# A change to a kernel

A Trainium2 kernel in Tile for eight cores. Each change is traced through the code before it is run; then its result is given, and at the end why.

## The inputs

From the reference program:

~~~python
kernel_name = 'mk_xattn_ffn_d2_seqx_r8_789dbe'
~~~

The reference program's inputs, by name, type and shape, before any split over the cores:

~~~text
x: bfloat16 [64, 64, 128]
ctx_1024: bfloat16 [64, 64, 128]
L0_xattn_Wq: bfloat16 [128, 128]
L0_xattn_bq: bfloat16 [128]
L0_xattn_Wk: bfloat16 [128, 128]
L0_xattn_bk: bfloat16 [128]
L0_xattn_Wv: bfloat16 [128, 128]
L0_xattn_bv: bfloat16 [128]
L0_xattn_Wo: bfloat16 [128, 128]
L0_xattn_bo: bfloat16 [128]
L0_ffn_router_w: bfloat16 [128, 16]
L0_ffn_gate_w: bfloat16 [16, 128, 128]
L0_ffn_up_w: bfloat16 [16, 128, 128]
L0_ffn_down_w: bfloat16 [16, 128, 128]
L1_xattn_Wq: bfloat16 [128, 1024]
L1_xattn_bq: bfloat16 [1024]
L1_xattn_Wk: bfloat16 [128, 1024]
L1_xattn_bk: bfloat16 [1024]
L1_xattn_Wv: bfloat16 [128, 1024]
L1_xattn_bv: bfloat16 [1024]
L1_xattn_Wo: bfloat16 [1024, 128]
L1_xattn_bo: bfloat16 [128]
L1_ffn_w1: bfloat16 [512, 128]
L1_ffn_w2: bfloat16 [128, 512]
~~~

## The kernel

This version passes the check below.

~~~python
import numpy as np
import concourse.bass as bass
from concourse.masks import make_identity
from concourse import mybir
F32 = mybir.dt.float32
F16 = mybir.dt.float16
BF16 = mybir.dt.bfloat16
U32 = mybir.dt.uint32
ALU = mybir.AluOpType
AF = mybir.ActivationFunctionType
AX = mybir.AxisListType
BATCH = ("core_a", "core_b", "hbm")
GROUPS = [list(range(8))]
ENGS = {
    mybir.EngineType.PE,
    mybir.EngineType.Activation,
    mybir.EngineType.DVE,
    mybir.EngineType.Pool,
    mybir.EngineType.SP,
}
def input_shard_spec():
    return {"x": (BATCH, None, None), "ctx_1024": (BATCH, None, None)}
def kernel(tc, ins, outs):
    nc = tc.nc
    V, S, G, T = nc.vector, nc.scalar, nc.gpsimd, nc.tensor
    out = outs[0]
    ident = np.eye(128, dtype=np.float32)
    tri = np.triu(np.ones((128, 128), np.float32), 1)
    cst = np.concatenate([ident, -ident, tri, np.ones((128, 128), np.float32)], axis=1)
    hm = np.zeros((128, 4), np.float32)
    hm[np.arange(128), (np.arange(128) // 8) % 4] = 1.0
    io = np.tile(np.arange(16, dtype=np.float32)[None], (128, 1))
    cst32 = np.concatenate([hm, io], axis=1)
    low = np.tril(np.ones((8, 8), np.float32), -1)
    d_cst = nc.inline_tensor(cst.astype(np.float16), name="cst16")
    d_cst32 = nc.inline_tensor(cst32, name="cst32")
    d_low = nc.inline_tensor(low, name="clow")
    d_w = nc.dram_tensor("d_wT", [16, 512], F16)
    with (
        tc.sbuf_pool(name="wp", bufs=1) as wp,
        tc.sbuf_pool(name="ap", bufs=1) as ap,
        tc.sbuf_pool(name="sc", bufs=3) as sc,
        tc.psum_pool(name="ps", bufs=1) as ps,
        tc.manual_schedule(engines=ENGS),
    ):
        NB = {"sp": 3, "tp": 2, "ac": 3}
        def bank(tag, dt=F32, shape=None):
            return ps.tile(shape or [128, 512], dt, tag=tag, name=tag, bufs=NB[tag])
        def load(eng, name, shape, ap_in, dt=BF16):
            t = wp.tile(shape, dt, name="w_" + name)
            eng.dma_start(out=t[:], in_=ap_in)
            return t
        SP, AQ = nc.sync, nc.scalar
        x_sb = load(SP, "x", [128, 4, 128], ins["x"][:, :, :].flatten_outer_dims().rearrange("(i p) d -> p i d", p=128))
        ctx_sb = load(AQ, "ctx", [128, 4, 128], ins["ctx_1024"][:, :, :].flatten_outer_dims().rearrange("(i p) d -> p i d", p=128))
        c16 = load(SP, "c16", [128, 512], d_cst[:, :], F16)
        w0k = load(AQ, "0k", [128, 128], ins["L0_xattn_Wk"][:, :])
        w0q = load(SP, "0q", [128, 128], ins["L0_xattn_Wq"][:, :])
        w0v = load(AQ, "0v", [128, 128], ins["L0_xattn_Wv"][:, :])
        bvec = wp.tile([128, 3], BF16, name="bvec")
        for n, k in ((1, "L0_xattn_bk"), (0, "L0_xattn_bq"), (2, "L0_xattn_bv")):
            SP.dma_start(out=bvec[:, n : n + 1], in_=ins[k][:].rearrange("(p o) -> p o", o=1))
        c32 = load(SP, "c32", [128, 20], d_cst32[:, :], F32)
        w1k = load(SP, "1k", [128, 1024], ins["L1_xattn_Wk"][:, :])
        b1k = load(SP, "b1k", [128, 8], ins["L1_xattn_bk"][:].rearrange("(a p) -> p a", p=128))
        bo_b = wp.tile([128, 2, 128], BF16, name="bo_b")
        SP.dma_start(out=bo_b[:, 0, :], in_=ins["L0_xattn_bo"][:].partition_broadcast(128))
        w0o = load(SP, "0o", [128, 128], ins["L0_xattn_Wo"][:, :])
        w1v = load(SP, "1v", [128, 1024], ins["L1_xattn_Wv"][:, :])
        bv_b = load(SP, "bvb", [128, 1024], ins["L1_xattn_bv"][:].partition_broadcast(128))
        w_r = load(SP, "r", [128, 16], ins["L0_ffn_router_w"][:, :])
        w_g = load(SP, "g", [128, 16, 128], ins["L0_ffn_gate_w"][:, :, :].rearrange("e d h -> d e h"))
        w_u = load(SP, "u", [128, 16, 128], ins["L0_ffn_up_w"][:, :, :].rearrange("e d h -> d e h"))
        SP.dma_start(out=bo_b[:, 1, :], in_=ins["L1_xattn_bo"][:].partition_broadcast(128))
        pid = nc.sync.partition_id()
        low_b = load(SP, "low", [128, 8], d_low[bass.ds(pid, 1), :].to_broadcast([128, 8]), F32)
        f1 = load(SP, "f1", [128, 4, 128], ins["L1_ffn_w1"][:, :].rearrange("(a p) d -> p a d", p=128))
        f2 = load(SP, "f2", [128, 512], ins["L1_ffn_w2"][:, :])
        w_d = load(SP, "d", [128, 16, 128], ins["L0_ffn_down_w"][:, :, :].rearrange("e h d -> h e d"))
        w1q = load(SP, "1q", [128, 1024], ins["L1_xattn_Wq"][:, :])
        w1o = load(SP, "1o", [128, 8, 128], ins["L1_xattn_Wo"][:, :].rearrange("(a p) d -> p a d", p=128))
        id16, nid16, tri16, one16 = (c16[:, n * 128 : n * 128 + 128] for n in range(4))
        hmask = c32[:, 0:4]
        iota16 = c32[:, 4:20]
        warm = wp.tile([128, 512], BF16, name="warm")
        V.memset(warm[:], 0.0)
        idb = wp.tile([128, 128], BF16, name="idb")
        make_identity(nc, idb[:])
        S.preload_act_table_set("natural_log_exp_and_others")
        eps = wp.tile([128, 1], F32, name="eps")
        G.memset(eps[:], 1e-5)
        nmag = wp.tile([128, 1], F32, name="nmag")
        G.memset(nmag[:], -1536.0)
        zero16 = wp.tile([1, 640], F16, name="zero16")
        G.memset(zero16[:], 0.0)
        ones32 = wp.tile([128, 128], F32, name="ones32")
        G.memset(ones32[:], 1.0)
        qTm = ap.tile([128, 4, 512], F16, name="qTm")
        G.memset(qTm[:], 0.0)
        vbd = ap.tile([128, 8, 16, 9], F16, name="vbd")
        G.memset(vbd[:], 0.0)
        for par in range(2):
            G.memset(vbd[par * 64 : par * 64 + 64, :, par::2, 8:9], 1.0)
        K1 = ap.tile([128, 2, 8, 512], F16, name="K1")
        G.memset(K1[:, 1, :, :], 0.0)
        def mm(out_, lhsT, rhs, start=True, stop=True):
            return T.matmul(out_, lhsT=lhsT, rhs=rhs, start=start, stop=stop, skip_group_check=True)
        def warmup(n, tag):
            wu = bank(tag)
            for _ in range(n):
                mm(wu[:], warm[:, 0:128], warm[:])
        def ln_stats(src, tag, sel):
            n = len(sel)
            st = sc.tile([128, n, 6], F32, name="st")
            mv = ap.tile([128, n, 2], F32, name="mv_" + tag)
            for k, i in enumerate(sel):
                V.bn_stats(out=st[:, k, :], in_=src[:, i, :])
            for k, i in enumerate(sel):
                V.bn_aggr(out=mv[:, k, :], in_=st[:, k, :])
            rs = ap.tile([128, n], F32, name="rs_" + tag)
            S.activation(rs[:], mv[:, :, 1], AF.Ln, bias=eps[:, 0:1])
            S.activation(rs[:], rs[:], AF.Exp, scale=-0.5)
            return mv, rs
        def ln_norm(src, dst, mv, rs, sel):
            for k, i in enumerate(sel):
                V.tensor_scalar(dst[:, i, :], src[:, i, :], mv[:, k, 0:1], rs[:, k : k + 1], op0=ALU.subtract, op1=ALU.mult)
        def transp(tag, src, sel, idt, dt):
            pt = bank(tag, dt)
            for k, i in enumerate(sel):
                T.transpose(pt[:, k * 128 : (k + 1) * 128], src[:, i, :], idt)
            return pt
        xn = ap.tile([128, 4, 128], F16, name="xn0")
        mvs = [ln_stats(x_sb, "l0a", (0, 1))]
        mvs.append(ln_stats(x_sb, "l0b", (2, 3)))
        qs = wp.tile([128, 3], F32, name="qs")
        ctxT = ap.tile([128, 512], BF16, name="ctxT")
        warmup(9, "sp")
        pt = transp("tp", ctx_sb, range(4), idb[:], BF16)
        S.copy(ctxT[:], pt[:])
        ln_norm(x_sb, xn, *mvs[0], (0, 1))
        ln_norm(x_sb, xn, *mvs[1], (2, 3))
        xnT = ap.tile([128, 512], F16, name="xnT0")
        pt = transp("tp", xn, range(4), id16, F16)
        V.tensor_copy(xnT[:], pt[:])
        V.tensor_copy(qs[:], bvec[:])
        qb = wp.tile([128, 1], F32, name="qb")
        V.tensor_scalar(qb[:], qs[:, 0:1], 1.0 / np.sqrt(8.0), None, op0=ALU.mult)
        kp = bank("sp")
        mm(kp[:], w0k[:], ctxT[:])
        kT = ap.tile([128, 512], F16, name="kT")
        S.activation(kT[:], kp[:], AF.Identity, bias=qs[:, 1:2])
        qp = bank("sp")
        mm(qp[:], w0q[:], xnT[:])
        for r in (0, 2):
            sl = slice(32 * r, 32 * r + 32)
            S.activation(qTm[sl, r, :], qp[sl, :], AF.Identity, bias=qb[sl, 0:1], scale=1.0 / np.sqrt(8.0))
        kTm = ap.tile([128, 8, 4, 64], F16, name="kTm")
        for j in range(4):
            V.tensor_scalar(kTm[:, :, j, :], kT[:].rearrange("p (b k) -> p b k", b=8), hmask[:, j : j + 1], None, op0=ALU.mult)
        for r in (1, 3):
            sl = slice(32 * r, 32 * r + 32)
            V.tensor_scalar(qTm[sl, r, :], qp[sl, :], 1.0 / np.sqrt(8.0), qb[sl, 0:1], op0=ALU.mult, op1=ALU.add)
        xb = ap.tile([128, 4, 128], F32, name="xb")
        G.tensor_tensor(xb[:], x_sb[:], bo_b[:, 0:1, :].to_broadcast([128, 4, 128]), op=ALU.add)
        def vproj(half):
            vp = bank("ac")
            for bb in range(4):
                b = half * 4 + bb
                for par in range(2):
                    mm(vp[par * 64 : par * 64 + 64, bb * 128 : (bb + 1) * 128], ctxT[:, b * 64 : b * 64 + 64], w0v[:])
            v4 = vp[:].rearrange("p (b h two d) -> p b h two d", b=4, two=2, d=8)
            for par in range(2):
                sl = slice(par * 64, par * 64 + 64)
                S.copy(vbd[sl, half * 4 : half * 4 + 4, par::2, 0:8], v4[sl, :, :, par, :])
        kb = wp.tile([128, 8], F32, name="kb")
        V1 = ap.tile([128, 4, 1024], F16, name="V1")
        def cp(eng, o, i_):
            if eng == "a":
                S.copy(o, i_)
            else:
                V.tensor_copy(o, i_)
        def f_K(a, tag, eng):
            pk = bank(tag)
            mm(pk[:], w1k[:, a * 128 : a * 128 + 128], ctxT[:])
            if a == 0:
                V.tensor_copy(kb[:], b1k[:])
            if eng == "a":
                S.activation(K1[:, 0, a, :], pk[:], AF.Identity, bias=kb[:, a : a + 1])
            else:
                V.tensor_scalar(K1[:, 0, a, :], pk[:], kb[:, a : a + 1], None, op0=ALU.add)
            G.tensor_copy(K1[64:128, 1, a, :], K1[64:128, 0, a, :])
            G.memset(K1[64:128, 0, a, :], 0.0)
        def f_V(i, g, tag, eng):
            gs = slice(g * 512, g * 512 + 512)
            pv = bank(tag)
            mm(pv[:], ctxT[:, i * 128 : i * 128 + 128], w1v[:, gs], stop=(eng == "v"))
            if eng == "a":
                mm(pv[:], one16[0:1, :], bv_b[0:1, gs], start=False)
                S.copy(V1[:, i, gs], pv[:])
            else:
                V.tensor_tensor(V1[:, i, gs], pv[:], bv_b[:, gs], op=ALU.add)
        fills = [(f_K, a, "a") for a in range(8)] + [(f_V, n // 2, n % 2, "a") for n in range(8)]
        def fill(tag="ac"):
            if fills:
                f, *a, eng = fills.pop(0)
                f(*a, tag, eng)
        un = [dict() for _ in range(8)]
        def l0_S(n):
            pp, r = divmod(n, 4)
            sp = un[n]["sp"] = bank("sp")
            for p in range(2):
                for bb in range(2):
                    b = (pp * 2 + p) * 2 + bb
                    mm(
                        sp[bb * 64 : bb * 64 + 64, p * 256 : p * 256 + 256],
                        qTm[:, r, b * 64 : b * 64 + 64],
                        kTm[:, b, :, :],
                        start=(p == 0),
                    )
            mx = un[n]["mx"] = sc.tile([128, 8], F16, name="mx0")
            V.tensor_reduce(mx[:], sp[:].rearrange("p (g k) -> p g k", k=64), axis=AX.X, op=ALU.max)
        def l0_M(n):
            sp, mx = un[n]["sp"], un[n]["mx"]
            mm(sp[:], nid16, mx[:].unsqueeze(2).to_broadcast([128, 8, 64]), start=False)
            pe = un[n]["pe"] = sc.tile([128, 512], F16, name="pe0")
            S.activation(pe[:], sp[:], AF.Exp)
        def l0_T(n):
            pe = un[n]["pe"]
            ptp = bank("tp", F16)
            for c in range(4):
                T.transpose(ptp[:, c * 128 : (c + 1) * 128], pe[:, c * 128 : (c + 1) * 128], id16)
            pT = un[n]["pT"] = sc.tile([128, 4, 128], F16, name="pT0")
            V.tensor_copy(pT[:], ptp[:].rearrange("p (c q) -> p c q", c=4))
        def l0_P(n):
            pp, r = divmod(n, 4)
            pT = un[n]["pT"]
            for p in range(2):
                for jj in range(2):
                    for bb in range(2):
                        b = (pp * 2 + p) * 2 + bb
                        h = 4 * r + 2 * jj
                        mm(oall[pp][bb * 64 : bb * 64 + 64, p, h : h + 2, :], pT[:, p * 2 + jj, bb * 64 : bb * 64 + 64], vbd[:, b, h : h + 2, :])
        ctxo = ap.tile([128, 4, 128], F16, name="ctxo")
        ctxoT = ap.tile([128, 512], F16, name="ctxoT")
        x1 = ap.tile([128, 4, 128], F32, name="x1")
        xn2 = ap.tile([128, 4, 128], F16, name="xn2")
        xn2T = ap.tile([128, 512], F16, name="xn2T")
        m8 = ap.tile([128, 4, 8], F32, name="m8")
        i8 = ap.tile([128, 4, 8], U32, name="i8")
        i2 = ap.tile([128, 4, 2], F32, name="i2")
        oh = ap.tile([128, 4, 2, 16], F16, name="oh")
        ex = ap.tile([128, 4, 18], F32, name="ex")
        def chain(pp, tag):
            ts = slice(pp * 2, pp * 2 + 2)
            cs = slice(pp * 256, pp * 256 + 256)
            sel = (pp * 2, pp * 2 + 1)
            rc = sc.tile([128, 2, 16], F32, name="rc0")
            V.reciprocal(rc[:], oall[pp][:, :, :, 8])
            V.tensor_tensor(
                ctxo[:, ts, :].rearrange("p i (h d) -> p i h d", d=8),
                oall[pp][:, :, :, 0:8],
                rc[:].unsqueeze(3).to_broadcast([128, 2, 16, 8]),
                op=ALU.mult,
            )
            yield
            pt = transp(tag, ctxo, sel, id16, F16)
            S.activation(ctxoT[:, cs], pt[:, 0:256], AF.Identity, bias=qs[:, 2:3])
            yield
            ao = bank(tag)
            for k, i in enumerate(sel):
                mm(ao[:, k * 128 : (k + 1) * 128], ctxoT[:, i * 128 : (i + 1) * 128], w0o[:])
            V.tensor_tensor(x1[:, ts, :], ao[:, 0:256].rearrange("p (i d) -> p i d", i=2), xb[:, ts, :], op=ALU.add)
            yield
            mv, rs = ln_stats(x1, f"l1{pp}", sel)
            yield
            ln_norm(x1, xn2, mv, rs, sel)
            yield
            pt = transp(tag, xn2, sel, id16, F16)
            V.tensor_copy(xn2T[:, cs], pt[:, 0:256])
            yield
            lp = bank(tag)
            for k, i in enumerate(sel):
                mm(lp[:, k * 16 : (k + 1) * 16], xn2T[:, i * 128 : (i + 1) * 128], w_r[:])
            lg = lp[:, 0:32].rearrange("p (i e) -> p i e", i=2)
            for k, i in enumerate(sel):
                V.max(m8[:, i, :], lg[:, k, :])
            yield
            V.tensor_tensor(ex[:, ts, 0:16], lg, m8[:, ts, 0:1].to_broadcast([128, 2, 16]), op=ALU.subtract)
            V.tensor_tensor(ex[:, ts, 16:18], m8[:, ts, 0:2], m8[:, ts, 0:1].to_broadcast([128, 2, 2]), op=ALU.subtract)
            S.activation(ex[:, ts, :], ex[:, ts, :], AF.Exp)
            for k, i in enumerate(sel):
                V.max_index(i8[:, i, :], m8[:, i, :], lg[:, k, :])
            V.tensor_copy(i2[:, ts, :], i8[:, ts, 0:2])
            for k in range(2):
                V.tensor_tensor(
                    oh[:, ts, k, :],
                    iota16.unsqueeze(1).to_broadcast([128, 2, 16]),
                    i2[:, ts, k : k + 1].to_broadcast([128, 2, 16]),
                    op=ALU.is_equal,
                )
            yield
        ab = ap.tile([128, 2], F32, name="ab")
        sw = ap.tile([128, 6], F32, name="sw")
        fT = []
        fqs = []
        def fw_abs(n, tag, eng):
            f = f1[:].rearrange("p a d -> p (a d)") if n == 0 else f2[:]
            V.tensor_reduce(ab[:, n : n + 1], f, axis=AX.X, op=ALU.add, apply_absolute_value=True)
        def fw_s(tag, eng):
            pab = bank(tag)
            mm(pab[:, 0:2], ones32[:], ab[:])
            V.tensor_scalar(sw[:, 0:2], pab[:, 0:2], 1.0 / 65536.0, 1e-5, op0=ALU.mult, op1=ALU.max)
            V.tensor_scalar(sw[:, 2:4], sw[:, 0:2], 0.5, None, op0=ALU.mult)
            V.tensor_scalar(sw[:, 4:6], sw[:, 0:2], -0.5, None, op0=ALU.mult)
        def fw_q(n, tag, eng):
            f = f1[:].rearrange("p a d -> p (a d)") if n == 0 else f2[:]
            neg = ap.tile([128, 512], F16, name=f"fneg{n}")
            V.tensor_scalar(neg[:], f, sw[:, 4 + n : 5 + n], None, op0=ALU.is_lt)
            fq = ap.tile([128, 512], F16, name=f"fq{n}")
            V.tensor_scalar(fq[:], f, sw[:, 2 + n : 3 + n], None, op0=ALU.is_gt)
            fqs.append((fq, neg))
        def fw_p(n):
            fq, neg = fqs[n]
            G.tensor_tensor(fq[:], fq[:], neg[:], op=ALU.subtract)
        def fw_T(n, tag, eng):
            fq = fqs[n][0]
            pt = bank(tag, F16)
            for a in range(4):
                T.transpose(pt[:, a * 128 : a * 128 + 128], fq[:, a * 128 : a * 128 + 128], id16)
            t = ap.tile([128, 512], F16, name=f"fT{n}")
            cp(eng, t[:], pt[:])
            fT.append(t)
        vproj(0)
        vproj(1)
        warmup(2, "sp")
        l0_S(0)
        l0_S(1)
        l0_M(0)
        oall = [bank("ac", F32, [128, 2, 16, 9]) for _ in range(2)]
        ch0 = chain(0, "ac")
        for n in range(9):
            if n + 2 < 8:
                l0_S(n + 2)
            if n + 1 < 8:
                l0_M(n + 1)
            if n < 8:
                l0_T(n)
            if 0 <= n - 1 < 8:
                l0_P(n - 1)
            if n >= 5:
                next(ch0, None)
                next(ch0, None)
            else:
                fill()
        ch1 = chain(1, "tp")
        plan = {0: "d", 1: "f", 2: "f", 3: "d", 4: "ff", 5: "f", 6: "s"}
        for k in range(8):
            next(ch1, 0)
            next(ch0, None)
            for c in plan.get(k, ""):
                if c == "f":
                    fill("sp")
                elif c == "d":
                    fw_abs(k // 3, None, None)
                else:
                    fw_s("ac", None)
            if 3 <= k < 7:
                warmup(1, "sp")
        S.preload_act_table_set("silu_and_others")
        cpk = bank("ac")
        for i in range(4):
            mm(cpk[:, 0:32], one16, oh[:, i, :, :], start=(i == 0), stop=(i == 3))
        cnt = ap.tile([128, 32], F32, name="cnt")
        V.tensor_copy(cnt[:], cpk[:, 0:32])
        every = ap.tile([128, 8, 32], F32, name="every")
        with tc.collective(replica_groups=GROUPS, shared_outs=[every[:]], sems=1) as cc:
            (recv,) = cc.sems
            inc = cc.remote_dma_broadcast_einops(every[:], cnt[:], remote_sem=recv, repeat="R p f -> S p R f")
            cc.wait_inc(recv, inc, acquire=[every[:]])
        fw_q(0, None, None)
        fw_q(1, None, None)
        wT = ap.tile([16, 512], F16, name="wT")
        wbs = ap.tile([128, 16, 512], F16, name="wbs")
        def router_pre(st):
            zs = ap.tile([128, 4], F32, name="zs")
            V.tensor_reduce(zs[:], ex[:, :, 0:16], axis=AX.X, op=ALU.add)
            V.reciprocal(zs[:], zs[:])
            w2 = st["w2"] = ap.tile([128, 4, 2], F32, name="w2")
            V.tensor_tensor(w2[:], ex[:, :, 16:18], zs[:].unsqueeze(2).to_broadcast([128, 4, 2]), op=ALU.mult)
            rk = bank("ac")
            for i in range(4):
                dst = rk[:, i * 32 : i * 32 + 32]
                for i2_ in range(i):
                    mm(dst, one16, oh[:, i2_, :, :], start=(i2_ == 0), stop=False)
                mm(dst, tri16, oh[:, i, :, :], start=(i == 0))
            rks = st["rks"] = ap.tile([128, 4, 32], F32, name="rks")
            V.tensor_copy(rks[:], rk[:, 0:128].rearrange("p (i f) -> p i f", i=4))
        def router_post(st):
            rks, w2 = st["rks"], st["w2"]
            G.tensor_tensor(every[:], every[:], low_b[:].unsqueeze(2).to_broadcast([128, 8, 32]), op=ALU.mult)
            base = ap.tile([128, 32], F32, name="base")
            V.tensor_reduce(base[:], every[:].rearrange("p r f -> p f r"), axis=AX.X, op=ALU.add)
            V.tensor_tensor(rks[:], rks[:], base[:].unsqueeze(1).to_broadcast([128, 4, 32]), op=ALU.add)
            kp_ = ap.tile([128, 4, 32], F32, name="kp_")
            V.scalar_tensor_tensor(kp_[:], rks[:], 640.0, oh[:].rearrange("p i k e -> p i (k e)"), op0=ALU.is_lt, op1=ALU.mult)
            for k in range(2):
                V.tensor_tensor(kp_[:, :, k * 16 : k * 16 + 16], kp_[:, :, k * 16 : k * 16 + 16], w2[:, :, k : k + 1].to_broadcast([128, 4, 16]), op=ALU.mult)
            wt = ap.tile([128, 4, 16], F16, name="wt")
            V.tensor_tensor(wt[:], kp_[:, :, 0:16], kp_[:, :, 16:32], op=ALU.add)
            st["wt"] = wt
        def router_T(st):
            wt = st["wt"]
            wtp = bank("ac", F16)
            for i in range(4):
                T.transpose(wtp[0:16, i * 128 : i * 128 + 128], wt[:, i, :], id16)
            V.tensor_copy(wT[:], wtp[0:16, :])
            SP.dma_start(out=d_w[:, :], in_=wT[:])
            for q in range(4):
                SP.dma_start(
                    out=wbs[:, q * 4 : q * 4 + 4, :].rearrange("p e t -> p (e t)"),
                    in_=d_w[q * 4 : q * 4 + 4, :].flatten().partition_broadcast(128),
                )
        hids = []
        def moe_gate(e):
            gp = bank("sp")
            mm(gp[:], w_g[:, e, :], xn2T[:])
            up = bank("tp")
            mm(up[:], w_u[:, e, :], xn2T[:])
            sg = sc.tile([128, 512], F16, name="sg")
            S.activation(sg[:], gp[:], AF.Silu)
            hid = ap.tile([128, 512], F16, name=f"hid{e}")
            if e in (1, 3, 5, 7):
                us = sc.tile([128, 512], F16, name="us")
                S.copy(us[:], up[:])
                G.tensor_tensor(hid[:], us[:], sg[:], op=ALU.mult)
            else:
                V.tensor_tensor(hid[:], up[:], sg[:], op=ALU.mult)
            hids.append(hid)
        rst = {}
        hws = {}
        def moe_w(e, eng):
            hws[e] = ap.tile([128, 512], F16, name=f"hw{e}")
            eng.tensor_tensor(hws[e][:], wbs[:, e, :], hids[e][:], op=ALU.mult)
        def moe_d(e, last=False):
            for i in range(4):
                mm(y[:, i * 128 : (i + 1) * 128], hws[e][:, i * 128 : (i + 1) * 128], w_d[:, e, :], start=False, stop=last)
        y = None
        dn = []
        vw = {8: (6,), 9: (7,), 10: (8,), 11: (9,), 12: (10,), 13: (11, 12), 14: (13,), 15: (14,)}
        for e in range(16):
            if e == 1:
                router_post(rst)
                fw_p(0)
                fw_p(1)
            moe_gate(e)
            if e == 0:
                router_pre(rst)
            if e == 2:
                router_T(rst)
            if e == 7:
                y = bank("ac")
                mm(y[:], zero16[0:1, 0:128], zero16[0:1, 128:640])
            if e in (8, 9):
                fw_T(e - 8, "ac", "a")
            if e not in (1, 2):
                fill("ac")
            for _ in range(2):
                if dn and dn[0][1] <= e - 2:
                    moe_d(dn.pop(0)[0])
            if 7 <= e < 13:
                moe_w(e - 7, G)
                dn.append((e - 7, e))
            for g in vw.get(e, ()):
                moe_w(g, V)
                dn.append((g, e))
        S.preload_act_table_set("natural_log_exp_and_others")
        moe_w(15, V)
        for e in [d[0] for d in dn] + [15]:
            moe_d(e, last=(e == 15))
        x2 = ap.tile([128, 4, 128], F32, name="x2")
        x2b = ap.tile([128, 4, 128], F32, name="x2b")
        xn3 = ap.tile([128, 4, 128], F16, name="xn3")
        xn3T = ap.tile([128, 512], F16, name="xn3T")
        x3 = ap.tile([128, 4, 128], F32, name="x3")
        def pre1_a(pp):
            ts = slice(pp * 2, pp * 2 + 2)
            V.tensor_tensor(x2[:, ts, :], y[:, pp * 256 : pp * 256 + 256].rearrange("p (i d) -> p i d", i=2), x1[:, ts, :], op=ALU.add)
            G.tensor_tensor(x2b[:, ts, :], x2[:, ts, :], bo_b[:, 1:2, :].to_broadcast([128, 2, 128]), op=ALU.add)
            return ln_stats(x2, f"l2{pp}", (pp * 2, pp * 2 + 1))
        def pre1_n(pp, mv, rs):
            ln_norm(x2, xn3, mv, rs, (pp * 2, pp * 2 + 1))
        def pre1_t(pp):
            pt = transp("tp", xn3, (pp * 2, pp * 2 + 1), id16, F16)
            S.copy(xn3T[:, pp * 256 : pp * 256 + 256], pt[:, 0:256])
        qT1 = ap.tile([128, 8, 512], F16, name="qT1")
        def l1_Q(pp, c, eng):
            pq = bank("tp")
            cs = slice(pp * 256, pp * 256 + 256)
            for k in range(2):
                a = c * 2 + k
                mm(pq[:, k * 256 : k * 256 + 256], w1q[:, a * 128 : a * 128 + 128], xn3T[:, cs])
            cp(eng, qT1[:, c * 2 : c * 2 + 2, cs], pq[:].rearrange("p (a t) -> p a t", a=2))
        ul = [dict() for _ in range(8)]
        def l1_S(n):
            i, par = divmod(n, 2)
            sp = ul[n]["sp"] = bank("sp")
            for a in range(8):
                for bb in range(2):
                    b = 2 * i + bb
                    mm(
                        sp[bb * 64 : bb * 64 + 64, a * 64 : a * 64 + 64],
                        K1[:, par, a, b * 64 : b * 64 + 64],
                        qT1[:, a, b * 64 : b * 64 + 64],
                        start=(a == 0),
                    )
            mx = ul[n]["mx"] = sc.tile([128, 8], F16, name="mx1")
            V.tensor_reduce(mx[:], sp[:].rearrange("p (h q) -> p h q", q=64), axis=AX.X, op=ALU.max)
        def l1_M(n):
            sp, mx = ul[n]["sp"], ul[n]["mx"]
            mm(sp[:], nid16, mx[:].unsqueeze(2).to_broadcast([128, 8, 64]), start=False)
            pe = ul[n]["pe"] = sc.tile([128, 8, 64], F16, name="pe1")
            S.activation(pe[:], sp[:].rearrange("p (h q) -> p h q", q=64), AF.Exp)
        def l1_R(n):
            pe = ul[n]["pe"]
            sm = sc.tile([128, 8], F32, name="sm1")
            V.tensor_reduce(sm[:], pe[:], axis=AX.X, op=ALU.add)
            V.tensor_scalar(sm[:], sm[:], 8.0, None, op0=ALU.mult)
            V.reciprocal(sm[:], sm[:])
            pn = ul[n]["pn"] = sc.tile([128, 8, 64], F16, name="pn1")
            G.tensor_tensor(pn[:], pe[:], sm[:].unsqueeze(2).to_broadcast([128, 8, 64]), op=ALU.mult)
        po = {}
        def l1_P(n):
            i, par = divmod(n, 2)
            ps_ = slice(par * 64, par * 64 + 64)
            if par == 0:
                po[i] = (bank("ac"), bank("ac"))
            for a in range(8):
                h = 2 * a + par
                for bb in range(2):
                    sl = slice(bb * 64, bb * 64 + 64)
                    mm(po[i][bb][ps_, a * 64 : a * 64 + 64], V1[sl, i, h * 64 : h * 64 + 64], ul[n]["pn"][sl, a, :])
            if par == 1:
                ot = sc.tile([128, 8, 2, 64], F16, name="ot")
                po[i] += (ot,)
                for bb in range(2):
                    S.copy(ot[:, :, bb, :], po[i][bb][:].rearrange("p (a q) -> p a q", a=8))
        def l1_W(i):
            ot = po[i][2]
            pw = bank("tp")
            for a in range(8):
                mm(pw[:, 0:128], ot[:, a, :, :], w1o[:, a, :], start=(a == 0), stop=(a == 7))
            V.tensor_tensor(x3[:, i, :], pw[:, 0:128], x2b[:, i, :], op=ALU.add)
        xn4 = ap.tile([128, 4, 128], F16, name="xn4")
        am = ap.tile([128, 4], F32, name="am")
        ra = ap.tile([128, 4], F32, name="ra")
        xq = ap.tile([128, 4, 128], F16, name="xq")
        xqT = ap.tile([128, 512], F16, name="xqT")
        am2 = ap.tile([128, 4], F32, name="am2")
        ra2 = ap.tile([128, 4], F32, name="ra2")
        res = ap.tile([128, 4, 128], BF16, name="res")
        def pre(pp):
            sel = (2 * pp, 2 * pp + 1)
            ts = slice(2 * pp, 2 * pp + 2)
            mv, rs = ln_stats(x3, f"l3{pp}", sel)
            yield
            ln_norm(x3, xn4, mv, rs, sel)
            V.tensor_reduce(am[:, ts], xn4[:, ts, :], axis=AX.X, op=ALU.max, apply_absolute_value=True)
            yield
            V.tensor_scalar(am[:, ts], am[:, ts], 1.0 / 127.0, 1e-5 / 127.0, op0=ALU.mult, op1=ALU.max)
            V.reciprocal(ra[:, ts], am[:, ts])
            V.tensor_scalar(am[:, ts], am[:, ts], sw[:, 0:1], None, op0=ALU.mult)
            for i in sel:
                V.tensor_scalar(xq[:, i, :], xn4[:, i, :], ra[:, i : i + 1], 1536.0, op0=ALU.mult, op1=ALU.add)
            yield
            pt = transp("ac", xq, sel, id16, F16)
            V.tensor_scalar(xqT[:, pp * 256 : pp * 256 + 256], pt[:, 0:256], -1536.0, None, op0=ALU.add)
            yield
        warmup(6, "sp")
        st0 = pre1_a(0)
        st1 = pre1_a(1)
        pre1_n(0, *st0)
        pre1_t(0)
        pre1_n(1, *st1)
        warmup(2, "sp")
        for c in range(4):
            l1_Q(0, c, "av"[c % 2])
        pre1_t(1)
        l1_S(0)
        l1_S(1)
        l1_M(0)
        pr0 = pre(0)
        for n in range(11):
            if n + 2 < 8:
                l1_S(n + 2)
            if n + 1 < 8:
                l1_M(n + 1)
            if n < 8:
                l1_R(n)
            if n < 2:
                l1_Q(1, n, "a")
                if n == 1:
                    l1_Q(1, 2, "a")
                    l1_Q(1, 3, "a")
            if 0 <= n - 2 < 8:
                l1_P(n - 2)
            if n >= 4 and n % 2 == 0:
                l1_W((n - 4) // 2)
            if n >= 7:
                next(pr0, None)
        for _ in pr0:
            pass
        for _ in pre(1):
            pass
        S.preload_act_table_set("gelu_and_others")
        ft = [dict() for _ in range(4)]
        def ffn_a(i, tag):
            hp = bank(tag)
            mm(hp[:], xqT[:, i * 128 : i * 128 + 128], fT[0][:])
            hg = ft[i]["hg"] = sc.tile([128, 512], F16, name="hg", bufs=4)
            S.activation(hg[:], hp[:], AF.Gelu, scale=am[:, i : i + 1])
        def ffn_b(i):
            hg = ft[i]["hg"]
            V.tensor_reduce(am2[:, i : i + 1], hg[:], axis=AX.X, op=ALU.max, apply_absolute_value=True)
            V.tensor_scalar(am2[:, i : i + 1], am2[:, i : i + 1], 1.0 / 127.0, 1e-5 / 127.0, op0=ALU.mult, op1=ALU.max)
            V.reciprocal(ra2[:, i : i + 1], am2[:, i : i + 1])
            hq = ft[i]["hq"] = sc.tile([128, 512], F16, name="hq")
            V.tensor_scalar(hq[:], hg[:], ra2[:, i : i + 1], 1536.0, op0=ALU.mult, op1=ALU.add)
            V.tensor_scalar(am2[:, i : i + 1], am2[:, i : i + 1], sw[:, 1:2], None, op0=ALU.mult)
        def ffn_c(i):
            hq = ft[i]["hq"]
            pt = bank("tp", F16)
            for a in range(4):
                T.transpose(pt[:, a * 128 : a * 128 + 128], hq[:, a * 128 : a * 128 + 128], id16)
            hqT = ft[i]["hqT"] = sc.tile([128, 512], F16, name="hqT")
            S.activation(hqT[:], pt[:], AF.Identity, bias=nmag[:, 0:1])
        def ffn_d(i):
            hqT = ft[i]["hqT"]
            po_ = bank("ac")
            for a in range(4):
                mm(po_[:, 0:128], hqT[:, a * 128 : a * 128 + 128], fT[1][:, a * 128 : a * 128 + 128], start=(a == 0), stop=(a == 3))
            V.scalar_tensor_tensor(res[:, i, :], po_[:, 0:128], am2[:, i : i + 1], x3[:, i, :], op0=ALU.mult, op1=ALU.add)
        allr = [ap.tile([128, 8, 128], BF16, name=f"allr{i}") for i in range(4)]
        of = out[:, :, :].flatten_outer_dims().rearrange("(r i p) d -> p r i d", r=8, i=4)
        def gather(i):
            with tc.collective(replica_groups=GROUPS, shared_outs=[allr[i][:]], sems=1) as cc:
                (recv,) = cc.sems
                inc = cc.remote_dma_broadcast_einops(allr[i][:], res[:, i, :], remote_sem=recv, repeat="R p f -> S p R f")
                cc.wait_inc(recv, inc, acquire=[allr[i][:]])
            nc.sync.dma_start(out=of[:, :, i, :], in_=allr[i][:])
        for i in range(4):
            ffn_a(i, "sp" if i < 3 else "ac")
        for i in range(6):
            if i < 4:
                ffn_b(i)
                ffn_c(i)
            if i >= 2:
                ffn_d(i - 2)
                gather(i - 2)
~~~

## The check

Each version is built for the chip and then run in the instruction-level simulator with its race detector on. The run must end, and the outputs must be finite and agree with the reference within bounds. A version can fail by a data race, a semaphore race, a deadlock, NaN or inf, wrong values, a read of memory that it has not written, or a refusal by the build. The simulator fills memory that was never written with NaN and refuses most reads of bytes that still belong to an earlier tile. Tile gives a tile its slot at its first write; tiles of one tag take their slots in the order in which the code first writes them, while other ready work may be reordered; a deadlock over slots is found when the kernel is built. The race detector takes semaphore waits and drains, with what follows from them, as order. Queue order serves between TensorE's matmuls and transposes, except in the row-tile case below; on another engine it does not order a compute instruction's write after an earlier compute instruction's read, whatever the distance. It also counts as data races, when nothing orders them, two engines on one PSUM bank and 32-partition quadrant, reads included; two matmuls from different row tiles of one tiling mode into one bank and quadrant; and two Pool instructions in which different Q7 cores both read or both write the same 16 partitions, the cores being counted from each operand's start partition. A wait on an engine's compute instruction covers its earlier compute instructions. Most reads of SBUF or PSUM bytes last written under another tensor's name are refused, padding included.

## Change 1, to the kernel above

~~~diff
--- before.py
+++ after.py
@@ -35,7 +35,7 @@
     d_cst = nc.inline_tensor(cst.astype(np.float16), name="cst16")
     d_cst32 = nc.inline_tensor(cst32, name="cst32")
     d_low = nc.inline_tensor(low, name="clow")
-    d_w = nc.dram_tensor("d_wT", [16, 512], F16)
+    d_w = nc.dram_tensor("d_wT", [2, 16, 256], F16)
     with (
         tc.sbuf_pool(name="wp", bufs=1) as wp,
         tc.sbuf_pool(name="ap", bufs=1) as ap,
@@ -69,13 +69,13 @@
         w1v = load(SP, "1v", [128, 1024], ins["L1_xattn_Wv"][:, :])
         bv_b = load(SP, "bvb", [128, 1024], ins["L1_xattn_bv"][:].partition_broadcast(128))
         w_r = load(SP, "r", [128, 16], ins["L0_ffn_router_w"][:, :])
+        f1 = load(SP, "f1", [128, 4, 128], ins["L1_ffn_w1"][:, :].rearrange("(a p) d -> p a d", p=128))
+        f2 = load(SP, "f2", [128, 512], ins["L1_ffn_w2"][:, :])
         w_g = load(SP, "g", [128, 16, 128], ins["L0_ffn_gate_w"][:, :, :].rearrange("e d h -> d e h"))
         w_u = load(SP, "u", [128, 16, 128], ins["L0_ffn_up_w"][:, :, :].rearrange("e d h -> d e h"))
         SP.dma_start(out=bo_b[:, 1, :], in_=ins["L1_xattn_bo"][:].partition_broadcast(128))
         pid = nc.sync.partition_id()
         low_b = load(SP, "low", [128, 8], d_low[bass.ds(pid, 1), :].to_broadcast([128, 8]), F32)
-        f1 = load(SP, "f1", [128, 4, 128], ins["L1_ffn_w1"][:, :].rearrange("(a p) d -> p a d", p=128))
-        f2 = load(SP, "f2", [128, 512], ins["L1_ffn_w2"][:, :])
         w_d = load(SP, "d", [128, 16, 128], ins["L0_ffn_down_w"][:, :, :].rearrange("e h d -> h e d"))
         w1q = load(SP, "1q", [128, 1024], ins["L1_xattn_Wq"][:, :])
         w1o = load(SP, "1o", [128, 8, 128], ins["L1_xattn_Wo"][:, :].rearrange("(a p) d -> p a d", p=128))
@@ -93,6 +93,8 @@
         G.memset(nmag[:], -1536.0)
         zero16 = wp.tile([1, 640], F16, name="zero16")
         G.memset(zero16[:], 0.0)
+        mhalf = wp.tile([128, 4], F32, name="mhalf")
+        G.memset(mhalf[:], -0.5)
         ones32 = wp.tile([128, 128], F32, name="ones32")
         G.memset(ones32[:], 1.0)
         qTm = ap.tile([128, 4, 512], F16, name="qTm")
@@ -109,7 +111,7 @@
             wu = bank(tag)
             for _ in range(n):
                 mm(wu[:], warm[:, 0:128], warm[:])
-        def ln_stats(src, tag, sel):
+        def ln_stats(src, tag, sel, on_pool=True):
             n = len(sel)
             st = sc.tile([128, n, 6], F32, name="st")
             mv = ap.tile([128, n, 2], F32, name="mv_" + tag)
@@ -118,8 +120,11 @@
             for k, i in enumerate(sel):
                 V.bn_aggr(out=mv[:, k, :], in_=st[:, k, :])
             rs = ap.tile([128, n], F32, name="rs_" + tag)
-            S.activation(rs[:], mv[:, :, 1], AF.Ln, bias=eps[:, 0:1])
-            S.activation(rs[:], rs[:], AF.Exp, scale=-0.5)
+            if on_pool:
+                G.tensor_scalar(rs[:], mv[:, :, 1], 1e-5, -0.5, op0=ALU.add, op1=ALU.pow)
+            else:
+                S.activation(rs[:], mv[:, :, 1], AF.Ln, bias=eps[:, 0:1])
+                S.activation(rs[:], rs[:], AF.Exp, scale=-0.5)
             return mv, rs
         def ln_norm(src, dst, mv, rs, sel):
             for k, i in enumerate(sel):
@@ -130,8 +135,8 @@
                 T.transpose(pt[:, k * 128 : (k + 1) * 128], src[:, i, :], idt)
             return pt
         xn = ap.tile([128, 4, 128], F16, name="xn0")
-        mvs = [ln_stats(x_sb, "l0a", (0, 1))]
-        mvs.append(ln_stats(x_sb, "l0b", (2, 3)))
+        mvs = [ln_stats(x_sb, "l0a", (0, 1), False)]
+        mvs.append(ln_stats(x_sb, "l0b", (2, 3), False))
         qs = wp.tile([128, 3], F32, name="qs")
         ctxT = ap.tile([128, 512], BF16, name="ctxT")
         warmup(9, "sp")
@@ -199,7 +204,7 @@
                 S.copy(V1[:, i, gs], pv[:])
             else:
                 V.tensor_tensor(V1[:, i, gs], pv[:], bv_b[:, gs], op=ALU.add)
-        fills = [(f_K, a, "a") for a in range(8)] + [(f_V, n // 2, n % 2, "a") for n in range(8)]
+        fills = [(f_K, a, "a") for a in range(8)] + [(f_V, n // 2, n % 2, "a" if n < 1 else "v") for n in range(8)]
         def fill(tag="ac"):
             if fills:
                 f, *a, eng = fills.pop(0)
@@ -287,7 +292,6 @@
             yield
             V.tensor_tensor(ex[:, ts, 0:16], lg, m8[:, ts, 0:1].to_broadcast([128, 2, 16]), op=ALU.subtract)
             V.tensor_tensor(ex[:, ts, 16:18], m8[:, ts, 0:2], m8[:, ts, 0:1].to_broadcast([128, 2, 2]), op=ALU.subtract)
-            S.activation(ex[:, ts, :], ex[:, ts, :], AF.Exp)
             for k, i in enumerate(sel):
                 V.max_index(i8[:, i, :], m8[:, i, :], lg[:, k, :])
             V.tensor_copy(i2[:, ts, :], i8[:, ts, 0:2])
@@ -347,26 +351,63 @@
                 l0_T(n)
             if 0 <= n - 1 < 8:
                 l0_P(n - 1)
+            if n < 5:
+                fill()
+            if n in (1, 2):
+                fw_abs(n - 1, None, None)
+            if n == 3:
+                fw_s("ac", None)
+            if n in (4, 5):
+                fw_q(n - 4, None, None)
+                fw_p(n - 4)
+            if n == 6:
+                S.preload_act_table_set("silu_and_others")
             if n >= 5:
                 next(ch0, None)
                 next(ch0, None)
-            else:
-                fill()
-        ch1 = chain(1, "tp")
-        plan = {0: "d", 1: "f", 2: "f", 3: "d", 4: "ff", 5: "f", 6: "s"}
+        hid = [ap.tile([128, 2, 2, 256], F16, name=f"hid{k}") for k in range(8)]
+        pend = []
+        def gate_pair(hf, ep, pool=False):
+            cs = slice(hf * 256, hf * 256 + 256)
+            gp = bank("sp")
+            up = bank("tp")
+            for k in range(2):
+                mm(gp[:, k * 256 : k * 256 + 256], w_g[:, 2 * ep + k, :], xn2T[:, cs])
+            for k in range(2):
+                mm(up[:, k * 256 : k * 256 + 256], w_u[:, 2 * ep + k, :], xn2T[:, cs])
+            gate_act(hid[ep][:, hf, :, :], gp, up, pool)
+        def gate_exp(e, pool=False):
+            gp = bank("sp")
+            mm(gp[:], w_g[:, e, :], xn2T[:])
+            up = bank("tp")
+            mm(up[:], w_u[:, e, :], xn2T[:])
+            gate_act(hid[e // 2][:, :, e % 2, :], gp, up, pool)
+        def gate_act(dst, gp, up, pool):
+            sg = sc.tile([128, 2, 256], F16, name="sg", bufs=4)
+            S.activation(sg[:], gp[:].rearrange("p (a t) -> p a t", a=2), AF.Silu)
+            if pool:
+                us = sc.tile([128, 512], F16, name="us")
+                S.copy(us[:], up[:])
+                up = us
+            pend.append((G if pool else V, dst, up[:].rearrange("p (a t) -> p a t", a=2), sg))
+        def gate_hid():
+            if pend:
+                eng, dst, up, sg = pend.pop(0)
+                eng.tensor_tensor(dst, up, sg[:], op=ALU.mult)
+        ch1 = chain(1, "ac")
+        plan = {0: "g", 1: "F", 2: "fg", 3: "gf", 4: "f", 5: "g", 6: "F"}
+        ng = 0
         for k in range(8):
             next(ch1, 0)
-            next(ch0, None)
+            gate_hid()
             for c in plan.get(k, ""):
-                if c == "f":
-                    fill("sp")
-                elif c == "d":
-                    fw_abs(k // 3, None, None)
+                if c == "g":
+                    gate_pair(0, ng, pool=(ng == 0))
+                    ng += 1
                 else:
-                    fw_s("ac", None)
-            if 3 <= k < 7:
-                warmup(1, "sp")
-        S.preload_act_table_set("silu_and_others")
+                    fill("sp" if c == "f" else "tp")
+        while pend:
+            gate_hid()
         cpk = bank("ac")
         for i in range(4):
             mm(cpk[:, 0:32], one16, oh[:, i, :, :], start=(i == 0), stop=(i == 3))
@@ -377,11 +418,14 @@
             (recv,) = cc.sems
             inc = cc.remote_dma_broadcast_einops(every[:], cnt[:], remote_sem=recv, repeat="R p f -> S p R f")
             cc.wait_inc(recv, inc, acquire=[every[:]])
-        fw_q(0, None, None)
-        fw_q(1, None, None)
         wT = ap.tile([16, 512], F16, name="wT")
-        wbs = ap.tile([128, 16, 512], F16, name="wbs")
+        wbs = ap.tile([128, 2, 16, 256], F16, name="wbs")
         def router_pre(st):
+            th = ap.tile([128, 4, 18], F32, name="th")
+            S.activation(th[:], ex[:], AF.Tanh, scale=0.5)
+            V.tensor_scalar(ex[:], th[:], -1.0, 1.0, op0=ALU.mult, op1=ALU.add)
+            V.reciprocal(ex[:], ex[:])
+            V.scalar_tensor_tensor(ex[:], th[:], 1.0, ex[:], op0=ALU.add, op1=ALU.mult)
             zs = ap.tile([128, 4], F32, name="zs")
             V.tensor_reduce(zs[:], ex[:, :, 0:16], axis=AX.X, op=ALU.add)
             V.reciprocal(zs[:], zs[:])
@@ -414,69 +458,56 @@
             for i in range(4):
                 T.transpose(wtp[0:16, i * 128 : i * 128 + 128], wt[:, i, :], id16)
             V.tensor_copy(wT[:], wtp[0:16, :])
-            SP.dma_start(out=d_w[:, :], in_=wT[:])
-            for q in range(4):
-                SP.dma_start(
-                    out=wbs[:, q * 4 : q * 4 + 4, :].rearrange("p e t -> p (e t)"),
-                    in_=d_w[q * 4 : q * 4 + 4, :].flatten().partition_broadcast(128),
-                )
-        hids = []
-        def moe_gate(e):
-            gp = bank("sp")
-            mm(gp[:], w_g[:, e, :], xn2T[:])
-            up = bank("tp")
-            mm(up[:], w_u[:, e, :], xn2T[:])
-            sg = sc.tile([128, 512], F16, name="sg")
-            S.activation(sg[:], gp[:], AF.Silu)
-            hid = ap.tile([128, 512], F16, name=f"hid{e}")
-            if e in (1, 3, 5, 7):
-                us = sc.tile([128, 512], F16, name="us")
-                S.copy(us[:], up[:])
-                G.tensor_tensor(hid[:], us[:], sg[:], op=ALU.mult)
-            else:
-                V.tensor_tensor(hid[:], up[:], sg[:], op=ALU.mult)
-            hids.append(hid)
+            SP.dma_start(out=d_w[:, :, :].rearrange("h e t -> e h t"), in_=wT[:].rearrange("e (h t) -> e h t", h=2))
+            for hf in range(2):
+                for q in range(2):
+                    SP.dma_start(
+                        out=wbs[:, hf, q * 8 : q * 8 + 8, :].rearrange("p e t -> p (e t)"),
+                        in_=d_w[hf, q * 8 : q * 8 + 8, :].flatten().partition_broadcast(128),
+                    )
         rst = {}
         hws = {}
-        def moe_w(e, eng):
-            hws[e] = ap.tile([128, 512], F16, name=f"hw{e}")
-            eng.tensor_tensor(hws[e][:], wbs[:, e, :], hids[e][:], op=ALU.mult)
-        def moe_d(e, last=False):
-            for i in range(4):
-                mm(y[:, i * 128 : (i + 1) * 128], hws[e][:, i * 128 : (i + 1) * 128], w_d[:, e, :], start=False, stop=last)
+        def moe_w(hf, ep, eng):
+            hws[hf, ep] = ap.tile([128, 2, 256], F16, name=f"hw{hf}_{ep}")
+            eng.tensor_tensor(hws[hf, ep][:], wbs[:, hf, 2 * ep : 2 * ep + 2, :], hid[ep][:, hf, :, :], op=ALU.mult)
+        def moe_d(hf, ep, last=False):
+            for k in range(2):
+                for t in range(2):
+                    i = hf * 2 + t
+                    mm(y[:, i * 128 : (i + 1) * 128], hws[hf, ep][:, k, t * 128 : t * 128 + 128], w_d[:, 2 * ep + k, :], start=False, stop=last)
         y = None
-        dn = []
-        vw = {8: (6,), 9: (7,), 10: (8,), 11: (9,), 12: (10,), 13: (11, 12), 14: (13,), 15: (14,)}
-        for e in range(16):
-            if e == 1:
+        wplan = {6: ((0, G),), 7: ((1, G), (2, V)), 8: ((3, V),), 9: ((4, V), (5, V)), 10: ((6, V), (7, V))}
+        dplan = {8: (0,), 9: (1, 2), 10: (3, 4)}
+        for u in range(12):
+            if u < 8:
+                gate_exp(8 + u, pool=u in (1, 3))
+            else:
+                gate_pair(1, u - 8)
+            while len(pend) > 1:
+                gate_hid()
+            if u == 0:
+                router_pre(rst)
+            if u == 1:
                 router_post(rst)
-                fw_p(0)
-                fw_p(1)
-            moe_gate(e)
-            if e == 0:
-                router_pre(rst)
-            if e == 2:
+            if u == 2:
                 router_T(rst)
-            if e == 7:
+            if u == 7:
                 y = bank("ac")
                 mm(y[:], zero16[0:1, 0:128], zero16[0:1, 128:640])
-            if e in (8, 9):
-                fw_T(e - 8, "ac", "a")
-            if e not in (1, 2):
+            if u in (4, 5):
+                fw_T(u - 4, "ac", "a")
+            if u not in (1, 2):
                 fill("ac")
-            for _ in range(2):
-                if dn and dn[0][1] <= e - 2:
-                    moe_d(dn.pop(0)[0])
-            if 7 <= e < 13:
-                moe_w(e - 7, G)
-                dn.append((e - 7, e))
-            for g in vw.get(e, ()):
-                moe_w(g, V)
-                dn.append((g, e))
+            for k in dplan.get(u, ()):
+                moe_d(0, k)
+            for k, eng in wplan.get(u, ()):
+                moe_w(0, k, eng)
+        while fills:
+            fill("ac")
         S.preload_act_table_set("natural_log_exp_and_others")
-        moe_w(15, V)
-        for e in [d[0] for d in dn] + [15]:
-            moe_d(e, last=(e == 15))
+        for k in (5, 6, 7):
+            moe_d(0, k, last=(k == 7))
+        gate_hid()
         x2 = ap.tile([128, 4, 128], F32, name="x2")
         x2b = ap.tile([128, 4, 128], F32, name="x2b")
         xn3 = ap.tile([128, 4, 128], F16, name="xn3")
@@ -558,60 +589,21 @@
         am2 = ap.tile([128, 4], F32, name="am2")
         ra2 = ap.tile([128, 4], F32, name="ra2")
         res = ap.tile([128, 4, 128], BF16, name="res")
-        def pre(pp):
-            sel = (2 * pp, 2 * pp + 1)
-            ts = slice(2 * pp, 2 * pp + 2)
-            mv, rs = ln_stats(x3, f"l3{pp}", sel)
+        def pre(i):
+            sel = (i,)
+            ts = slice(i, i + 1)
+            mv, rs = ln_stats(x3, f"l3{i}", sel)
             yield
             ln_norm(x3, xn4, mv, rs, sel)
             V.tensor_reduce(am[:, ts], xn4[:, ts, :], axis=AX.X, op=ALU.max, apply_absolute_value=True)
-            yield
             V.tensor_scalar(am[:, ts], am[:, ts], 1.0 / 127.0, 1e-5 / 127.0, op0=ALU.mult, op1=ALU.max)
             V.reciprocal(ra[:, ts], am[:, ts])
+            yield
+            V.tensor_scalar(xq[:, i, :], xn4[:, i, :], ra[:, i : i + 1], 1536.0, op0=ALU.mult, op1=ALU.add)
             V.tensor_scalar(am[:, ts], am[:, ts], sw[:, 0:1], None, op0=ALU.mult)
-            for i in sel:
-                V.tensor_scalar(xq[:, i, :], xn4[:, i, :], ra[:, i : i + 1], 1536.0, op0=ALU.mult, op1=ALU.add)
-            yield
             pt = transp("ac", xq, sel, id16, F16)
-            V.tensor_scalar(xqT[:, pp * 256 : pp * 256 + 256], pt[:, 0:256], -1536.0, None, op0=ALU.add)
-            yield
-        warmup(6, "sp")
-        st0 = pre1_a(0)
-        st1 = pre1_a(1)
-        pre1_n(0, *st0)
-        pre1_t(0)
-        pre1_n(1, *st1)
-        warmup(2, "sp")
-        for c in range(4):
-            l1_Q(0, c, "av"[c % 2])
-        pre1_t(1)
-        l1_S(0)
-        l1_S(1)
-        l1_M(0)
-        pr0 = pre(0)
-        for n in range(11):
-            if n + 2 < 8:
-                l1_S(n + 2)
-            if n + 1 < 8:
-                l1_M(n + 1)
-            if n < 8:
-                l1_R(n)
-            if n < 2:
-                l1_Q(1, n, "a")
-                if n == 1:
-                    l1_Q(1, 2, "a")
-                    l1_Q(1, 3, "a")
-            if 0 <= n - 2 < 8:
-                l1_P(n - 2)
-            if n >= 4 and n % 2 == 0:
-                l1_W((n - 4) // 2)
-            if n >= 7:
-                next(pr0, None)
-        for _ in pr0:
-            pass
-        for _ in pre(1):
-            pass
-        S.preload_act_table_set("gelu_and_others")
+            V.tensor_scalar(xqT[:, i * 128 : i * 128 + 128], pt[:, 0:128], -1536.0, None, op0=ALU.add)
+            yield
         ft = [dict() for _ in range(4)]
         def ffn_a(i, tag):
             hp = bank(tag)
@@ -647,12 +639,89 @@
                 inc = cc.remote_dma_broadcast_einops(allr[i][:], res[:, i, :], remote_sem=recv, repeat="R p f -> S p R f")
                 cc.wait_inc(recv, inc, acquire=[allr[i][:]])
             nc.sync.dma_start(out=of[:, :, i, :], in_=allr[i][:])
-        for i in range(4):
-            ffn_a(i, "sp" if i < 3 else "ac")
-        for i in range(6):
-            if i < 4:
-                ffn_b(i)
-                ffn_c(i)
-            if i >= 2:
-                ffn_d(i - 2)
-                gather(i - 2)
+        st0 = pre1_a(0)
+        moe_w(1, 4, V)
+        moe_w(1, 5, V)
+        moe_w(1, 6, G)
+        moe_d(1, 4)
+        pre1_n(0, *st0)
+        moe_d(1, 5)
+        pre1_t(0)
+        moe_w(1, 7, V)
+        moe_d(1, 6)
+        moe_w(1, 0, V)
+        moe_d(1, 7)
+        l1_Q(0, 0, "a")
+        l1_Q(0, 1, "v")
+        moe_w(1, 1, V)
+        moe_d(1, 0)
+        l1_Q(0, 2, "a")
+        l1_Q(0, 3, "v")
+        moe_w(1, 2, V)
+        moe_d(1, 1)
+        l1_S(0)
+        moe_w(1, 3, V)
+        moe_d(1, 2)
+        l1_S(1)
+        moe_d(1, 3, last=True)
+        l1_M(0)
+        st1 = pre1_a(1)
+        pr = [pre(i) for i in range(4)]
+        for n in range(11):
+            if n + 2 < 8:
+                l1_S(n + 2)
+            if n + 1 < 8:
+                l1_M(n + 1)
+            if n == 6:
+                S.preload_act_table_set("gelu_and_others")
+            if n == 0:
+                pre1_n(1, *st1)
+            if n < 8:
+                l1_R(n)
+            if n == 0:
+                pre1_t(1)
+            if n == 1:
+                for c in range(4):
+                    l1_Q(1, c, "av"[c % 2])
+            if 0 <= n - 2 < 8:
+                l1_P(n - 2)
+            if n >= 4 and n % 2 == 0:
+                l1_W((n - 4) // 2)
+            if n == 5:
+                next(pr[0])
+            if n == 6:
+                next(pr[0])
+            if n == 7:
+                next(pr[0])
+                next(pr[1])
+            if n == 8:
+                next(pr[1])
+                ffn_a(0, "sp")
+            if n == 9:
+                next(pr[1])
+                next(pr[2])
+                ffn_b(0)
+            if n == 10:
+                next(pr[3])
+                next(pr[2])
+                ffn_a(1, "sp")
+                ffn_c(0)
+        next(pr[2])
+        next(pr[3])
+        ffn_a(2, "sp")
+        ffn_d(0)
+        gather(0)
+        next(pr[3])
+        ffn_a(3, "sp")
+        ffn_b(1)
+        ffn_c(1)
+        ffn_b(2)
+        ffn_d(1)
+        gather(1)
+        ffn_c(2)
+        ffn_b(3)
+        ffn_d(2)
+        gather(2)
+        ffn_c(3)
+        ffn_d(3)
+        gather(3)
~~~

### Trace

1. Hunks in order.
 - `d_w` becomes [2,16,256].
 - The `f1`/`f2` loads move earlier on SP.
 - `mhalf` is added.
 - `ln_stats` gets a Pool path; the two layer-0 calls keep ScalarE.
 - V1 fills 1..7 go to "v".
 - The chain's Exp goes.
 - `fw_abs`, `fw_s`, `fw_q` and `fw_p` move into the n loop, with the silu preload at n=6.
 - `hid` becomes eight [128,2,2,256] tiles, with `gate_pair`, `gate_exp` and `pend`.
 - `ch1` takes tag "ac".
 - `router_pre` rebuilds exp from Tanh.
 - `wbs` becomes [128,2,16,256].
 - `moe_w`/`moe_d` work per half and pair.
 - `pre` goes per tile and the tail is interleaved.

2. `d_w`: the store views d_w as "e h t" against wT as [16,2,256]; shapes match. The loads take `d_w[hf, q * 8 : q * 8 + 8, :].flatten()`, 2048 contiguous elements, into `wbs[:, hf, q*8:q*8+8, :]`, also 2048. Two hf by two q cover all 8192 elements per partition. Order from wT store to reload is a Tile dependency on the same named tensor.

3. f1, f2: is any reader ahead of its load? `fw_abs` runs at n=1,2, `fw_s` at 3, `fw_q`/`fw_p` at 4,5. `ab` has both columns before `mm(pab[:, 0:2], ones32[:], ab[:])`, and `sw` precedes `fw_q`. `fw_T` at u=4,5 follows `fw_p`. `mhalf` is written and never read.

4. Pool path: `G.tensor_scalar(rs[:], mv[:, :, 1], 1e-5, -0.5, op0=ALU.add, op1=ALU.pow)`. Both operands are fp32 SBUF, so the ban on Pool in PSUM is not touched. The value is (var+eps)^-0.5 with a positive base. Whether Pool accepts pow the Trainium skill does not say; this stays an open legality risk. Operands start at partition 0, so Q7 cores match their own partitions. With n=1, mv[:, :, 1] is [128,1], as is rs.

5. "v" fills: `stop=(eng == "v")` closes the group, then VectorE adds one PSUM input and `bv_b` in SBUF. Legal. Count of fills: n=0..4 five (K0–4); plan F,f,f,f,F five (K5,K6,K7,V0,V1); u=0,3,4,5,6,7 six (V2..V7). Total 16; the later while loop is empty, and K1 is complete before `l1_S`.

6. Tag "ac" (3) in the n loop: oall[0] is first written at n=1, oall[1] at n=5. At n=3 a fill and then `pab` pass through the free slots, each read before the next. At n=5 both oall tiles are live and chain 0's transpose takes the third. Chain 0 steps twice at n=5,6,7,8: eight steps, complete. `l0_P(3)` at n=4 finishes oall[0] before n=5.

7. k loop: ch1 has eight steps for k=0..7. Could "tp" (2) run out with `up` pending?
 - k=0: up0 is copied at once to `us`.
 - k=1: F takes and frees a bank.
 - k=2: up1 pends; k=3 consumes it before up2 is allocated.
 - k=4 consumes up2, k=5 allocates up3, k=6 consumes it and then F.
 No more than one is outstanding. "ac" holds only chain 1's tile; `lp` lives over steps 7 and 8 with no other ac allocation there. xn2T[:, 0:256] was written in chain 0 at n=7, so `gate_pair(0, ...)` reads written bytes.

8. Softmax: (1+tanh(x/2))/(1-tanh(x/2)) equals exp(x). At x=0, th=0 gives 1; at very negative x, th near -1 gives near 0 over 2. No zero denominator arises because x is at most 0. Both chains have filled all 18 columns of all four tiles before u=0. max_index reads lg and m8, not ex. Values hold.

9. Expert loop: at u, `gate_exp` writes up(u) while up(u-1) is pending; up(u-2) was popped at u-1. Two tp banks suffice. sg has four slots, with at most two live. `hid[e // 2][:, :, e % 2, :]` is [128,2,256] with the token half first, matching "p (a t)"; `gate_pair` writes [:, hf] as pair by t. Experts 8..15 fill both halves; 0..7 take half 0 in the k loop and half 1 at u=8..11, the last by the trailing `gate_hid()`.

10. Half-0 products: moe_w 0 at u=6; 1,2 at 7; 3 at 8; 4,5 at 9; 6,7 at 10. hid[7] is finished at u=8. moe_d 0 at u=8, 1,2 at 9, 3,4 at 10, then 5,6,7. Each is after its moe_w. `y` is first written at u=7 by the zero matmul with start=True, which sets the bits of all columns, so the later start=False matmuls accumulate.

11. Half 1: moe_w 4,5,6,7,0,1,2,3 each precede the matching moe_d. Meanwhile `pre1_a(0)` reads y[:, 0:256] on VectorE while TensorE goes on to y[:, 256:512] of the same bank and quadrants. Is that a collision? Tile's bank tracker serialises two engines on one bank within a tensor, disjoint columns included, so `moe_d(1, 4)` waits for the read. Stop flags change no data.

12. Attention: `l1_Q(0, ...)` fills tokens 0..255 before `l1_S(0)`..`l1_S(3)`. `pre1_t(1)` at n=0 and `l1_Q(1, ...)` at n=1 precede `l1_S(4)` at n=2. The "sp" scores keep at most two live of three. y's last read, `pre1_a(1)`, precedes `l1_P(0)` at n=2, which takes two ac banks.

13. pre generators, three yields each: pr0 at n=5,6,7; pr1 at 7,8,9; pr2 at 9,10,after; pr3 at 10,after,after. No StopIteration. x3 tile i comes from `l1_W(i)` at n=4+2i: 4,6,8,10, each ahead of step one. The transpose on ac at n=7 follows `l1_P(5)`, which ends po[2]; at n=9 it follows `l1_P(7)`, which ends po[3]. No slot waits on a later reader.

14. FFN: ffn_a(0) at n=8 has xqT and the scaled am from n=7; ffn_a(1) at n=10 from n=9; ffn_a(2) and (3) follow their third steps. b, c, d run in order for every i, and gather(i) follows ffn_d(i). No Pool compute follows gather(0). Each core sends before waiting, in the same order, so the gathers do not wait on each other crosswise. The last Exp, l1_M(7) at n=6, precedes the gelu preload; the silu preload follows l0_M(7).

15. Space: hid stays 16 KiB, hw 16, wbs 16; growth is one sg buffer, th, `mhalf` and small statistics. Small growth.

16. Weighing: no unordered access, slot cycle or index fault is found. The riskiest new access is the read of half of y while the other half is being accumulated, closed by Tile's same-bank serialisation and the zero matmul with start=True. The residual doubt is Pool's pow. The forecast is a pass.

Verdict before the run: it passes the check (chance of passing: 83 in 100).

### Result

The version was refused by the build.

~~~text
AssertionError: tensor_scalar on nc.gpsimd: op0=add and op1=pow must each be one of bypass, add, subtract, mult, max, min, is_equal, is_gt, is_ge, is_le, is_lt, the Pool engine's TENSOR_SCALAR op set (neuron-cc: NCC_IXCG966 "Instruction engine check failed (Pool)"; a bit-vector op pair is a Vector-engine-only form there, NCC_IBIR766). not_equal and the bit-vector ops run on nc.vector.tensor_scalar; divide, pow, mod and abs_max on neither engine's tensor_scalar
~~~

## Trying a fix

The build refuses op0=add with op1=pow in a tensor_scalar on nc.gpsimd. The Pool set it prints has add but no pow, and the message rules pow out of VectorE's tensor_scalar too. The one such line is the change's `G.tensor_scalar(rs[:], mv[:, :, 1], 1e-5, -0.5, op0=ALU.add, op1=ALU.pow)` in `ln_stats`, which trace step 4 left open as a legality risk. Every call but the two layer-0 ones takes it, through `on_pool=True`. A repair must form (variance + 1e-5)^-0.5 outside the tensor_scalar, and better off ScalarE, where Ln and Exp would at some of these calls displace the silu and gelu tables. The unused `mhalf`, all -0.5, fits: add on Pool, then an elementwise pow of two tensors there.

~~~diff
--- before.py
+++ after.py
@@ -122,5 +122,6 @@
             rs = ap.tile([128, n], F32, name="rs_" + tag)
             if on_pool:
-                G.tensor_scalar(rs[:], mv[:, :, 1], 1e-5, -0.5, op0=ALU.add, op1=ALU.pow)
+                G.tensor_scalar(rs[:], mv[:, :, 1], 1e-5, None, op0=ALU.add)
+                G.tensor_tensor(rs[:], rs[:], mhalf[:, 0:n], op=ALU.pow)
             else:
                 S.activation(rs[:], mv[:, :, 1], AF.Ln, bias=eps[:, 0:1])
~~~

The tensor_scalar keeps only add, which is in the printed set, and the power moves to a tensor_tensor whose exponent is `mhalf`. With n at most 2 the four columns suffice; all operands are fp32 in SBUF from partition 0, so each core keeps its partitions, and no tile is added. The remaining risk is that Pool's tensor_tensor refuses pow as well, or that a fault after the build shows. The message limits its refusal to tensor_scalar, so a pass is likelier. Chance of passing: 80 in 100.

The patched version passed the check.

The run confirms that the build takes pow in Pool's `tensor_tensor` and that the values stay within the check's bounds; the patched version was not run on a chip. The patch cures the fault for the check. It gives up only the single fused instruction, at the price of a second Pool instruction per call, and keeps the power off ScalarE.

## Why change 1 failed

An instruction may use only the operations that its engine has for that instruction form: an ALU operation allowed in one form is not thereby allowed in another. The first half comes from the build's message; the second is borne out by the patched version, in which Pool's `tensor_tensor` takes the pow that its `tensor_scalar` is refused. Before the change every `ln_stats` call took the inverse square root through ScalarE's Ln and Exp, so no `tensor_scalar` on any engine carried a power.

On a chip. The build refuses this version, so no program exists and nothing reaches a chip.

The trace in hindsight. Step 4 stopped short. It quoted the exact line and checked memory, partitions and shape, then left pow on Pool as "an open legality risk". Step 16 kept that as "residual doubt" and still forecast a pass; that forecast is the false part.

The printed code held a hint. Step 3 says "`mhalf` is written and never read", yet a [128, 4] tile of -0.5 is just the operand that a tensor form of the power needs. That suggests a two-instruction form, but does not prove the refusal.

Step 13's "ahead of step one" holds for tile 3 too: `l1_W(3)` and the first `next(pr[3])` fall in the same trip n=10, in that order. The patched version passed, so no second fault was hidden behind the refusal.

To carry over. When a change moves arithmetic to Pool's `tensor_scalar`, check both op0 and op1 against that instruction's op set; pow is outside it on Pool and on the Vector engine alike. A constant tile that is written and never read beside such an instruction deserves a second look.
